# A change to a kernel

A Trainium2 kernel in Tile for eight cores. Each change is traced through the code before it is run; then its result is given, and at the end why.

## The inputs

From the reference program:

~~~python
kernel_name = 'mk_adaln_d1_jaxref_r8_e93e4c'
_drawn_inputs = setup_float32
def setup_float32(seed: int=0):
    np.random.seed(seed)
    _w = jnp.asarray
    def _L0_attn_setup():
        import jax, jax.numpy as jnp
        import numpy as np
        B, T, D = (4, 512, 128)
        EPS = 1e-06
        key = jax.random.key(0)
        ks = jax.random.split(key, 9)
        s = 0.02
        f32 = jnp.float32
        return {'x_seq': jax.random.normal(ks[0], (B, T, D), f32), 'W_q': jax.random.normal(ks[1], (D, D), f32) * s, 'b_q': jax.random.normal(ks[2], (D,), f32) * s, 'W_k': jax.random.normal(ks[3], (D, D), f32) * s, 'b_k': jax.random.normal(ks[4], (D,), f32) * s, 'W_v': jax.random.normal(ks[5], (D, D), f32) * s, 'b_v': jax.random.normal(ks[6], (D,), f32) * s, 'W_a': jax.random.normal(ks[7], (D, D), f32) * s, 'b_a': jax.random.normal(ks[8], (D,), f32) * s}
    _L0_attn_in = _L0_attn_setup()
    def _L0_ffn_setup():
        import jax, jax.numpy as jnp
        import numpy as np
        B, S, D, H, E, K = (4, 128, 128, 256, 8, 2)
        key = jax.random.key(0)
        ks = jax.random.split(key, 5)
        s = 0.02
        return {'x': jax.random.normal(ks[0], (B, S, D), jnp.float32), 'W1': jax.random.normal(ks[1], (E, H, D), jnp.float32) * s, 'b1': jnp.zeros((E, H), jnp.float32), 'W2': jax.random.normal(ks[2], (E, D, H), jnp.float32) * s, 'b2': jnp.zeros((E, D), jnp.float32), 'Wg': jax.random.normal(ks[3], (E, D), jnp.float32) * s, 'bg': jnp.zeros((E,), jnp.float32)}
    _L0_ffn_in = _L0_ffn_setup()
    _L0_c = _w((lambda *s: np.random.randn(*s).astype(np.float32) * 0.05)(16, 128))
    _L0_wmod = _w((lambda *s: np.random.randn(*s).astype(np.float32) * 0.05)(128, 6 * 128) * 128 ** (-0.5))
    _d = {'L0_attn_x_seq': _L0_attn_in['x_seq'], 'L0_attn_W_q': _L0_attn_in['W_q'], 'L0_attn_b_q': _L0_attn_in['b_q'], 'L0_attn_W_k': _L0_attn_in['W_k'], 'L0_attn_b_k': _L0_attn_in['b_k'], 'L0_attn_W_v': _L0_attn_in['W_v'], 'L0_attn_b_v': _L0_attn_in['b_v'], 'L0_attn_W_a': _L0_attn_in['W_a'], 'L0_attn_b_a': _L0_attn_in['b_a'], 'L0_ffn_W1': _L0_ffn_in['W1'], 'L0_ffn_b1': _L0_ffn_in['b1'], 'L0_ffn_W2': _L0_ffn_in['W2'], 'L0_ffn_b2': _L0_ffn_in['b2'], 'L0_ffn_Wg': _L0_ffn_in['Wg'], 'L0_ffn_bg': _L0_ffn_in['bg'], 'L0_c': _L0_c, 'L0_wmod': _L0_wmod}
    _x0 = _d['L0_attn_x_seq']
    _d['L0_attn_x_seq'] = jax.random.normal(jax.random.fold_in(jax.random.key(0), 1), (16, 256, 128), dtype=_x0.dtype)
    del _x0
    return _d
def setup_float32(seed=0):
    import zlib
    import numpy as np
    out = dict(_drawn_inputs(seed))
    spreads = {'L0_ffn_b1': (0.0, 0.8), 'L0_ffn_b2': (0.0, 0.456), 'L0_ffn_bg': (0.0, 0.717)}
    factors = {'L0_attn_W_q': 8.0,
     'L0_attn_b_q': 48.165,
     'L0_attn_W_k': 8.0,
     'L0_attn_b_k': 60.669,
     'L0_attn_W_v': 6.253,
     'L0_attn_b_v': 8.0,
     'L0_attn_W_a': 8.0,
     'L0_attn_b_a': 8.0,
     'L0_ffn_W1': 7.168,
     'L0_ffn_W2': 5.469,
     'L0_ffn_Wg': 3.318}
    for name, (base, spread) in spreads.items():
        noise = np.random.default_rng([zlib.crc32(name.encode()), seed]).standard_normal(out[name].shape)
        drawn = base * np.exp(spread * noise) if base else spread * noise
        out[name] = jnp.asarray(drawn.astype(out[name].dtype))
    for name, factor in factors.items():
        out[name] = (out[name] * factor).astype(out[name].dtype)
    return out
def setup_inputs():
    return {k: jnp.asarray(v).astype(jnp.bfloat16) for k, v in setup_float32(0).items()}
~~~

## The kernel

This version passes the check below. Lines that stand in the diff are not repeated here, as marked.

~~~python
# ... lines 1 to 3 stand in the diff
from concourse.libnrt import ArmIdentity, get_dma_mask_from_physical
F32 = mybir.dt.float32
BF16 = mybir.dt.bfloat16
U32 = mybir.dt.uint32
ALU = mybir.AluOpType
ACT = mybir.ActivationFunctionType
CORES = ("core_a", "core_b", "hbm")
NARMS = 128
def input_shard_spec():
    return {
        "L0_attn_x_seq": (CORES, None, None),
        "L0_c": (CORES, None),
        "L0_ffn_W1": (CORES, None, None),
        "L0_ffn_W2": (CORES, None, None),
    }
def chip_ranks(arm):
    base = arm.logical - arm.logical % 8
    got = {}
    for k in range(NARMS):
        a = ArmIdentity(k, n=NARMS)
# ... lines 24 to 42 stand in the diff
        return [sb.tile(shape, dt, name=f"{nm}{b}") for b in B]
    x = sb.tile([128, 2, 2, 128], BF16, name="x")
    cT = sb.tile([128, 2], BF16, name="cT")
    wmod = sb.tile([128, 768], BF16, name="wmod")
    wat = {n: sb.tile([128, 128], BF16, name="w" + n) for n in "akqv"}
    bat = {n: sb.tile([128, 1], BF16, name="b" + n) for n in "akqv"}
    w1 = sb.tile([128, 2, 128], BF16, name="w1")
    w2 = sb.tile([128, 256], BF16, name="w2")
    wg = sb.tile([128, 8], BF16, name="wg")
    b1 = sb.tile([128, 8, 2], BF16, name="b1")
    b2 = sb.tile([8, 128], BF16, name="b2")
    bgb = sb.tile([128, 8], BF16, name="bgb")
    sy.dma_start(out=x[:], in_=ins["L0_attn_x_seq"][:, :, :].rearrange("b (p j) d -> p b j d", j=2))
    sy.dma_start(out=cT[:], in_=ins["L0_c"][:, :].rearrange("b d -> d b"))
# ... lines 57 to 90 stand in the diff
    sc = pair([128, 512], BF16, "sc")
    every = pair([128, 8, 256], BF16, "every")
    wall = sb.tile([128, 8, 4, 128], BF16, name="wall")
# ... lines 94 to 361 stand in the diff
            for arm in tc.SwitchCoreId([mybir.EngineType.Pool], n=NARMS):
                ranks = chip_ranks(arm)
                me = arm.logical % 8
                dst = ranks[0]
                if me == 0:
                    total = sum(bin(get_dma_mask_from_physical(ranks[r].pa.phys, dst.pa.phys)).count("1")
                                for r in range(1, 8))
                    cc.wait_entry_barrier(synchronizes=[every[b][:]])
                    cc.wait_inc(recv, total, acquire=[every[b][:]])
                else:
                    cc.remote_dma(every[b][:, me, :], mine[b][:].rearrange("p j d -> p (j d)"),
                                  remote_sem=recv, pid=dst.pa.pnc, routing_id=dst.pa.rid,
                                  dma_engine_mask=get_dma_mask_from_physical(arm.pa.phys, dst.pa.phys))
# ... lines 375 to 419 stand in the diff
~~~

## The check

Each version is built for the chip and then run in the instruction-level simulator with its race detector on. The run must end, and the outputs must be finite and agree with the reference within bounds. A version can fail by a data race, a semaphore race, a deadlock, NaN or inf, wrong values, a read of memory that it has not written, or a refusal by the build. The simulator fills memory that was never written with NaN and refuses most reads of bytes that still belong to an earlier tile. Tile gives a tile its slot at its first write; tiles of one tag take their slots in the order in which the code first writes them, while other ready work may be reordered; a deadlock over slots is found when the kernel is built. The race detector takes semaphore waits and drains, with what follows from them, as order. Queue order serves between TensorE's matmuls and transposes, except in the row-tile case below; on another engine it does not order a compute instruction's write after an earlier compute instruction's read, whatever the distance. It also counts as data races, when nothing orders them, two engines on one PSUM bank and 32-partition quadrant, reads included; two matmuls from different row tiles of one tiling mode into one bank and quadrant; and two Pool instructions in which different Q7 cores both read or both write the same 16 partitions, the cores being counted from each operand's start partition. A wait on an engine's compute instruction covers its earlier compute instructions. Most reads of SBUF or PSUM bytes last written under another tensor's name are refused, padding included.

## Change 1, to the kernel above

~~~diff
--- before.py
+++ after.py
@@ -1,3 +1,4 @@
+from contextlib import ExitStack
 import concourse.bass as bass
 import concourse.tile as tile
 from concourse import mybir
@@ -24,19 +25,35 @@
         if base <= a.logical < base + 8:
             got[a.logical - base] = a
     return got
+ORDER = """
+fill.33 bna01.D sigc.A bna00.D bna10.D aga0.D bna11.D rra0.G silu3.D aga1.D pm.P rra1.G pw.P xn00.D xn01.D
+mod.D wT.A consts.G g2.D fill.1 ph0.P g1.D xn11.D g3.D xn10.D pT.P hT0.A g4.D dga0.D dga1.D ph1.P dgb00.G
+wmine.A pa0.P g5.D pkq0.P hT1.D A0.A dgb11.G pwv.P kT0.A eps0.D pkq1.P dgb01.G wvf.A pa1.P scan0.D qT0.A wgs.G
+fill.1 pv1.P kT1.A dgb10.G pv0.P wk0.D A1.A wgm.P b1f.G va0.A bcast.G eps1.D psc0.P va1.A kb.D scan1.D qT1.A
+mask0.D fill.4 pne0.P wk1.D pne1.P wgc.D num0.P psc1.P pgb.P den0.D mcp1.A x201.D x200.D bnb01.D mask1.G
+bnb00.D xT0.P gbb.A agb0.D wall.G num1.P xTc0.D rrb0.G den1.D fill.1 pl0.P x211.D x2g0.G xm01.D xm00.D lg0.D
+x210.D fill.3 ph20.P accx0.P mx00.D mx01.D x2g1.G bnb10.D h2b0.A ix01.D ix00.D dl0.D xT1.P bnb11.D ex0.A eq0.D
+z02.P agb1.D xTc1.A cm0.D z06.P rrb1.G comb0.D a020.A a021.D z00.P a060.A pct0.P a061.D xm10.D xm11.D z01.P
+a001.A y02.P a000.A z05.P a011.D a010.A y06.P a051.D z04.P a050.A y00.P combT0.A a041.D y01.P a040.A z03.P
+sc00.D ph21.P accb0.P a031.A z07.P h2b1.D pl1.P a030.A pp00.G a070.A a071.D y03.P lg1.D z11.P sc01.D acc00.P
+y07.P a110.A z14.P mx10.D a111.A z10.P sc03.D pp01.G y04.P a141.A y05.P a100.D a101.A pp03.G z15.P a140.A
+mx11.D acc01.P sc02.D y10.P a150.A y11.P dl1.D a151.A ix11.D y14.P pp02.G ix10.D eq1.D z13.P ex1.A z12.P cm1.D
+a130.A a131.D z17.P y15.P a121.A comb1.D a120.D acc02.P acc03.P a170.A z16.P sc10.D pct1.P a171.A y12.P a160.A
+mine0.D y13.P pp10.G a161.A sc12.D accx1.P combT1.A send0.G sc11.D y16.P accb1.P y17.P acc10.P acc11.P sc13.D
+acc12.P acc13.P mine1.D send1.G
+"""
 def kernel(tc, ins, outs):
     nc = tc.nc
     E = mybir.EngineType
     with (
         tc.tile_pool(name="sb", bufs=1) as sb,
-        tc.tile_pool(name="hp", bufs=4) as hp,
-        tc.tile_pool(name="psm", bufs=4, space=bass.MemoryType.PSUM) as psm,
-        tc.tile_pool(name="psw", bufs=2, space=bass.MemoryType.PSUM) as psw,
-        tc.tile_pool(name="psa", bufs=2, space=bass.MemoryType.PSUM) as psa,
+        tc.tile_pool(name="psm", bufs=3, space=bass.MemoryType.PSUM) as psm,
+        tc.tile_pool(name="psw", bufs=3, space=bass.MemoryType.PSUM) as psw,
+        tc.tile_pool(name="psa", bufs=1, space=bass.MemoryType.PSUM) as psa,
     ):
         with tc.manual_schedule(engines={E.PE, E.Activation, E.DVE, E.Pool}):
-            emit(tc, nc, ins, outs[0], sb, hp, psm, psw, psa)
-def emit(tc, nc, ins, out_d, sb, hp, psm, psw, psa):
+            emit(tc, nc, ins, outs[0], sb, psm, psw, psa)
+def emit(tc, nc, ins, out_d, sb, psm, psw, psa):
     v, s, g, pe, sy = nc.vector, nc.scalar, nc.gpsimd, nc.tensor, nc.sync
     B = range(2)
     def pair(shape, dt, nm):
@@ -57,34 +74,33 @@
     sy.dma_start(out=wmod[:], in_=ins["L0_wmod"][:, :])
     for n in "akq":
         sy.dma_start(out=wat[n][:], in_=ins[f"L0_attn_W_{n}"][:, :])
+    def bias(n):
+        sy.dma_start(out=bat[n][:], in_=ins[f"L0_attn_b_{n}"][:].unsqueeze(1))
+    bias("a")
     sy.dma_start(out=w1[:], in_=ins["L0_ffn_W1"][:, :, :].rearrange("e (p c) d -> p (e c) d", c=2))
     sy.dma_start(out=w2[:], in_=ins["L0_ffn_W2"][:, :, :].rearrange("e o h -> o (e h)"))
+    bias("k")
+    bias("q")
     sy.dma_start(out=wat["v"][:], in_=ins["L0_attn_W_v"][:, :])
-    for n in "akqv":
-        sy.dma_start(out=bat[n][:], in_=ins[f"L0_attn_b_{n}"][:].unsqueeze(1))
+    bias("v")
     sy.dma_start(out=wg[:], in_=ins["L0_ffn_Wg"][:, :].rearrange("e d -> d e"))
     sy.dma_start(out=bgb[:], in_=ins["L0_ffn_bg"][:].unsqueeze(0).to_broadcast([128, 8]))
     sy.dma_start(out=b1[:], in_=ins["L0_ffn_b1"][:, :].rearrange("e (p c) -> p e c", c=2))
     sy.dma_start(out=b2[:], in_=ins["L0_ffn_b2"][:, :])
+    dz = sb.tile([128, 128], BF16, name="dz")
+    v.memset(dz[:], 0.0)
     warm = sb.tile([1, 1], F32, name="warm")
-    v.memset(warm[:], 1.0)
-    s.activation(warm[:], warm[:], ACT.Sqrt)
-    epst = sb.tile([128, 1], F32, name="epst")
-    v.memset(epst[:], 1e-5)
+    v.memset(warm[:], 0.0)
+    s.activation(warm[:], warm[:], ACT.Sigmoid)
     idb = sb.tile([128, 128], BF16, name="idb")
     g.memset(idb[:], 0.0)
     g.affine_select(out=idb[:], in_=idb[:], compare_op=ALU.not_equal, fill=1.0, base=0,
                     pattern=[[-1, 128]], channel_multiplier=1)
-    ebase = sb.tile([128, 2, 2], F32, name="ebase")
-    v.memset(ebase[:, 0], 0.36787944117144233)
-    v.memset(ebase[:, 1], 2.718281828459045)
     moda = sb.tile([128, 6, 2], F32, name="moda")
     v.memset(moda[:], 0.0)
     v.memset(moda[:, 1:5:3, :], 1.0)
     mask = sb.tile([128, 384], BF16, name="mask")
-    v.memset(mask[:], 1.0)
-    onesb = sb.tile([1, 128], BF16, name="onesb")
-    v.memset(onesb[:], 1.0)
+    v.memset(mask[:, 256:384], 1.0)
     ones128 = sb.tile([128, 128], F32, name="ones128")
     v.memset(ones128[:], 1.0)
     va = pair([128, 2, 129], BF16, "va")
@@ -94,268 +110,350 @@
     for b in B:
         v.memset(va[b][:, :, 128:129], 1.0)
         v.memset(sc[b][:, 0:128], 0.0)
-    v.memset(every[0][:], 0.0)
+    zc = sb.tile([128, 1], F32, name="zc")
+    v.memset(zc[:], 0.0)
+    s.activation(every[0][:, 1:5].rearrange("p r f -> p (r f)"), zc[:].to_broadcast([128, 1024]), ACT.Copy)
     idf = sb.tile([128, 128], F32, name="idf")
-    g.memset(idf[:], 0.0)
-    g.affine_select(out=idf[:], in_=idf[:], compare_op=ALU.not_equal, fill=1.0, base=0,
-                    pattern=[[-1, 128]], channel_multiplier=1)
-    for o in (0, 128):
-        g.affine_select(out=mask[:, o:o + 128], in_=mask[:, o:o + 128], compare_op=ALU.is_ge, fill=0.0,
-                        base=0, pattern=[[1, 128]], channel_multiplier=-1)
     iot = sb.tile([128, 8], U32, name="iot")
-    g.iota(iot[:], pattern=[[1, 8]], base=0, channel_multiplier=0)
-    def ln_stats(src, nm):
-        st = sb.tile([128, 2, 6], F32, name="st" + nm)
-        mv = sb.tile([128, 2, 2], F32, name="mv" + nm)
-        rs = sb.tile([128, 2], F32, name="rs" + nm)
-        for j in B:
-            v.bn_stats(st[:, j, :], src[:, j, :])
-        for j in B:
-            v.bn_aggr(mv[:, j, :], st[:, j, :])
-        s.activation(rs[:], mv[:, :, 1], ACT.Sqrt, bias=epst[:])
-        return mv, rs
-    def ln_apply(dst, src, mv, rs):
-        v.reciprocal(rs[:], rs[:])
-        for j in B:
-            v.tensor_scalar(dst[:, j, :], src[:, j, :], mv[:, j, 0:1], rs[:, j:j + 1], ALU.subtract, ALU.mult)
-    sg = sb.tile([128, 2], F32, name="sg")
-    g.tensor_tensor(sg[:], ebase[:, 0], cT[:], ALU.pow)
-    g.memset(every[1][:], 0.0)
-    lnA = [ln_stats(x[:, 0], "a0")]
-    v.tensor_scalar(sg[:], sg[:], 1.0, None, ALU.add)
-    lnA.append(ln_stats(x[:, 1], "a1"))
-    v.reciprocal(sg[:], sg[:])
-    silu = sb.tile([128, 2], BF16, name="silu")
-    v.tensor_tensor(silu[:], sg[:], cT[:], ALU.mult)
-    pw = psw.tile([128, 3, 128], BF16, name="pw", tag="w")
-    for i, n in enumerate("akq"):
-        pe.transpose(pw[:, i, :], wat[n][:], idb[:])
-    wT = sb.tile([128, 3, 128], BF16, name="wT")
-    s.activation(wT[:], pw[:], ACT.Copy)
-    s.activation(warm[:], warm[:], ACT.Sigmoid)
-    pm = psa.tile([128, 6, 2], F32, name="pm", tag="a")
-    for j in range(6):
-        pe.matmul(pm[:, j, :], lhsT=wmod[:, j * 128:(j + 1) * 128], rhs=silu[:], start=True, stop=True)
-    mod = sb.tile([128, 6, 2], F32, name="mod")
+    epsr = sb.tile([1, 2, 129], F32, name="epsr")
+    v.memset(epsr[:], 0.0)
+    v.memset(epsr[:, :, 128:129], 1e-6)
+    onesf = sb.tile([1, 128], F32, name="onesf")
+    v.memset(onesf[:], 1.0)
+    v.memset(every[0][:, 5:8], 0.0)
+    g.memset(every[1][:, 1:8], 0.0)
+    bank = psa.tile([128, 512], F32, name="bank", tag="a")
     xn = pair([128, 2, 128], BF16, "xn")
     hT = pair([128, 256], BF16, "hT")
-    ph = [psm.tile([128, 2, 128], BF16, name="ph", tag="m") for b in B]
-    for b in B:
-        ln_apply(xn[b], x[:, b], *lnA[b])
-        if b == 0:
-            v.tensor_tensor(mod[:], pm[:], moda[:], ALU.add)
-        for j in B:
-            pe.transpose(ph[b][:, j, :], xn[b][:, j, :], idb[:])
-    for b in B:
-        v.tensor_scalar(hT[b][:].rearrange("d (p j) -> d j p", j=2), ph[b][:], mod[:, 1, b:b + 1], mod[:, 0, b:b + 1],
-                        ALU.mult, ALU.add)
-    pT = psw.tile([128, 4, 128], BF16, name="pT", tag="w")
-    w2v = w2[:].rearrange("o (p c) -> o c p", c=2)
-    for c in B:
-        pe.transpose(pT[:, c, :], w1[:, c, :], idb[:])
-        pe.transpose(pT[:, 2 + c, :], w2v[:, c, :], idb[:])
+    A = pair([128, 256], F32, "A")
+    kq = [pair([128, 256], BF16, "kT"), pair([128, 256], BF16, "qT")]
+    G = pair([128, 256], F32, "G")
+    wk = pair([128, 256], BF16, "wk")
+    x2 = pair([128, 2, 128], F32, "x2")
+    x2g = pair([128, 2, 128], F32, "x2g")
+    xTc = pair([128, 256], F32, "xTc")
+    rd = pair([128, 2], F32, "rd")
+    xm = pair([128, 2, 128], BF16, "xm")
+    h2b = pair([128, 256], BF16, "h2b")
+    lg = pair([128, 2, 8], F32, "lg")
+    mx = pair([128, 2, 8], F32, "mx")
+    ix = pair([128, 2, 8], U32, "ix")
+    dl = pair([128, 2, 2], F32, "dl")
+    tw = pair([128, 2, 2], F32, "tw")
+    eq = pair([128, 2, 2, 8], F32, "eq")
+    comb = pair([128, 2, 8], F32, "comb")
+    combT = pair([8, 256], BF16, "combT")
+    mine = pair([128, 2, 128], BF16, "mine")
+    st = [pair([128, 2, 6], F32, "sta"), pair([128, 2, 6], F32, "stb")]
+    mv = [pair([128, 2, 2], F32, "mva"), pair([128, 2, 2], F32, "mvb")]
+    rs = [pair([128, 2], F32, "rsa"), pair([128, 2], F32, "rsb")]
+    he = {(b, e): sb.tile([128, 2, 256], BF16, name=f"he{b}{e}") for b in B for e in range(8)}
+    pd = {(b, q): sb.tile([128, 2, 2, 128], BF16, name=f"pd{b}{q}") for b in B for q in range(4)}
+    pp = {(b, q): sb.tile([128, 2, 128], BF16, name=f"pp{b}{q}") for b in B for q in range(4)}
+    gbb = sb.tile([128, 2, 2, 128], F32, name="gbb")
+    mod = sb.tile([128, 6, 2], F32, name="mod")
+    wT = sb.tile([128, 3, 128], BF16, name="wT")
     wmine = sb.tile([128, 4, 128], BF16, name="wmine")
+    wv = sb.tile([128, 256], BF16, name="wv")
+    sg = sb.tile([128, 2], F32, name="sg")
+    silu = sb.tile([128, 2], BF16, name="silu")
+    wgs = sb.tile([128, 4, 8], F32, name="wgs")
+    wgc = sb.tile([128, 2, 8], F32, name="wgc")
+    kb = sb.tile([128, 2, 8], F32, name="kb")
+    b1f = sb.tile([128, 8, 2], F32, name="b1f")
     gate = sb.tile([128, 4, 2], F32, name="gate")
     sgn = sb.tile([128, 2, 2], F32, name="sgn")
     gm = sb.tile([128, 2, 2], F32, name="gm")
-    gv = mod[:, 2::3, :]
-    g.tensor_scalar(sgn[:], gv, 0.0, 2.0, ALU.is_ge, ALU.mult)
-    g.tensor_scalar(sgn[:], sgn[:], -1.0, None, ALU.add)
-    g.tensor_tensor(gm[:], gv, sgn[:], ALU.mult)
-    g.tensor_scalar(gm[:], gm[:], 0.25, None, ALU.max)
-    g.tensor_tensor(gate[:, 0:2, :], gm[:], sgn[:], ALU.mult)
-    A = pair([128, 256], F32, "A")
-    kT = pair([128, 256], BF16, "kT")
-    qT = pair([128, 256], BF16, "qT")
-    G = pair([128, 256], F32, "G")
-    wk = pair([128, 256], BF16, "wk")
-    pa = [None, None]
-    pkq = [None, None]
-    for b in B:
-        pa[b] = psm.tile([128, 256], F32, name="pa", tag="m")
-        pe.matmul(pa[b][:], lhsT=wT[:, 0, :], rhs=hT[b][:], start=True, stop=True)
-        s.activation(A[b][:], pa[b][:], ACT.Sigmoid, bias=bat["a"][:])
-    for b in B:
-        pkq[b] = psm.tile([128, 2, 256], F32, name="pkq", tag="m")
-        for i in B:
-            pe.matmul(pkq[b][:, i, :], lhsT=wT[:, 1 + i, :], rhs=hT[b][:], start=True, stop=True)
-    s.activation(kT[0][:], pkq[0][:, 0, :], ACT.Relu, bias=bat["k"][:])
-    s.activation(wmine[:], pT[:], ACT.Copy)
-    s.activation(qT[0][:], pkq[0][:, 1, :], ACT.Relu, bias=bat["q"][:])
-    s.activation(kT[1][:], pkq[1][:, 0, :], ACT.Relu, bias=bat["k"][:])
-    s.activation(qT[1][:], pkq[1][:, 1, :], ACT.Relu, bias=bat["q"][:])
-    def decay(b):
-        v.tensor_scalar(A[b][:], A[b][:], 1e-6, None, ALU.add)
-        rv = A[b][:, ::-1]
-        v.tensor_tensor_scan(G[b][:, ::-1], rv, rv, 1.0, ALU.mult, ALU.bypass)
     dga = sb.tile([128, 2, 128], BF16, name="dga")
     dgb = sb.tile([128, 2, 2, 128], F32, name="dgb")
-    for b in B:
-        v.tensor_scalar(dga[:, b, :], idb[:], gate[:, 0, b:b + 1], None, ALU.mult)
-    dgaf = dga[:].rearrange("p b d -> p (b d)")
-    pwv = psw.tile([128, 512], F32, name="pwv", tag="w")
-    pe.matmul(pwv[:, 0:256], lhsT=wat["v"][:], rhs=dgaf, start=True, stop=True)
-    pe.matmul(pwv[0:1, 256:512], lhsT=bat["v"][:], rhs=dgaf, start=True, stop=True)
-    wv = sb.tile([128, 256], BF16, name="wv")
-    bvr = sb.tile([1, 256], BF16, name="bvr")
-    s.activation(wv[:], pwv[:, 0:256], ACT.Copy)
-    s.activation(bvr[:], pwv[0:1, 256:512], ACT.Copy)
-    decay(0)
-    v.tensor_tensor(wk[0][:], kT[0][:], G[0][:], ALU.mult)
-    decay(1)
-    v.reciprocal(gate[:, 2:4, :], gate[:, 0:2, :])
-    for i in B:
-        for b in B:
-            g.tensor_scalar(dgb[:, i, b, :], idf[:], gate[:, 1 + 2 * i, b:b + 1], None, ALU.mult)
-    with tc.collective(replica_groups=[list(range(8))], shared_outs=[wall[:]], sems=1) as cc:
-        inc = cc.remote_dma_broadcast_einops(wall[:].rearrange("p e k d -> p e (k d)"),
-                                             wmine[:].rearrange("p k d -> p (k d)"), remote_sem=cc.sems[0],
-                                             repeat="R p f -> S p R f")
-        cc.wait_inc(cc.sems[0], inc, acquire=[wall[:]])
-    psc = [None, None]
-    pn = [None, None]
-    x2 = pair([128, 2, 128], F32, "x2")
-    rd = pair([128, 2], F32, "rd")
-    def scores(b):
-        psc[b] = psm.tile([128, 384], F32, name="psc", tag="m")
-        pe.matmul(psc[b][:, 0:128], lhsT=wk[b][:, 128:256], rhs=qT[b][:, 128:256], start=True, stop=True)
-        pe.matmul(psc[b][:, 128:384], lhsT=wk[b][:, 0:128], rhs=qT[b][:], start=True, stop=True)
-    def values(b):
-        pv = psm.tile([128, 2, 128], F32, name="pv", tag="m")
-        bs = slice(b * 128, (b + 1) * 128)
-        for k in B:
-            pe.matmul(pv[:, k, :], lhsT=hT[b][:, k * 128:(k + 1) * 128], rhs=wv[:, bs], start=True, stop=False)
-            pe.matmul(pv[:, k, :], lhsT=onesb[:], rhs=bvr[:, bs], start=False, stop=True)
-        s.activation(va[b][:, :, 0:128], pv[:], ACT.Copy)
-    def masked(b):
-        v.tensor_tensor(sc[b][:, 128:512], psc[b][:], mask[:], ALU.mult)
-    def numer(b):
-        pn[b] = psm.tile([128, 2, 129], F32, name="pn", tag="m")
+    acc = bank[:, 0:256]
+    acc3 = acc.rearrange("p (j d) -> p j d", j=2)
+    gv = mod[:, 2::3, :]
+    P = {}
+    ops = {}
+    def op(f):
+        ops[f.__name__] = f
+        return f
+    def flat(t):
+        return t.rearrange("p j d -> p (j d)")
+    def to(en, dst, src):
+        if en is s:
+            s.activation(dst, src, ACT.Copy)
+        else:
+            en.tensor_copy(dst, src)
+    def affine(en, dst, src, scale, shift):
+        if en is s:
+            s.activation(dst, src, ACT.Identity, scale=scale, bias=shift)
+        else:
+            en.tensor_scalar(dst, src, scale, shift, ALU.mult, ALU.add)
+    def fill(n):
+        for _ in range(n):
+            pe.matmul(bank[:, 256:384], lhsT=dz[:], rhs=dz[:], start=True, stop=True)
+    @op
+    def sigc(en):
+        s.activation(sg[:], cT[:], ACT.Sigmoid)
+    @op
+    def silu3(en):
+        v.tensor_tensor(silu[:], sg[:], cT[:], ALU.mult)
+    @op
+    def pm(en):
+        P["pm"] = psa.tile([128, 6, 2], F32, name="pm", tag="s")
+        for j in range(6):
+            pe.matmul(P["pm"][:, j, :], lhsT=wmod[:, j * 128:(j + 1) * 128], rhs=silu[:], start=True, stop=True)
+    ops["mod"] = lambda en: v.tensor_tensor(mod[:], P["pm"][:], moda[:], ALU.add)
+    ops["g1"] = lambda en: v.tensor_scalar(sgn[:], gv, 0.0, 2.0, ALU.is_ge, ALU.mult)
+    ops["g2"] = lambda en: v.scalar_tensor_tensor(gm[:], gv, -1.0, gv, ALU.mult, ALU.max)
+    ops["g3"] = lambda en: v.tensor_scalar(gm[:], gm[:], 0.25, None, ALU.max)
+    ops["g4"] = lambda en: v.scalar_tensor_tensor(gate[:, 0:2, :], sgn[:], -1.0, gm[:], ALU.add, ALU.mult)
+    ops["g5"] = lambda en: v.reciprocal(gate[:, 2:4, :], gate[:, 0:2, :])
+    @op
+    def consts(en):
+        g.memset(idf[:], 0.0)
+        g.affine_select(out=idf[:], in_=idf[:], compare_op=ALU.not_equal, fill=1.0, base=0,
+                        pattern=[[-1, 128]], channel_multiplier=1)
+        for o in (0, 128):
+            g.affine_select(out=mask[:, o:o + 128], in_=ones128[:], compare_op=ALU.is_ge, fill=0.0,
+                            base=0, pattern=[[1, 128]], channel_multiplier=-1)
+        g.iota(iot[:], pattern=[[1, 8]], base=0, channel_multiplier=0)
+    @op
+    def pw(en):
+        P["pw"] = psw.tile([128, 3, 128], BF16, name="pw", tag="w")
+        for i, n in enumerate("akq"):
+            pe.transpose(P["pw"][:, i, :], wat[n][:], idb[:])
+    ops["wT"] = lambda en: s.activation(wT[:], P["pw"][:], ACT.Copy)
+    @op
+    def pwv(en):
+        P["pwv"] = psw.tile([128, 256], F32, name="pwv", tag="w")
+        pe.matmul(P["pwv"][:], lhsT=wat["v"][:], rhs=flat(dga[:]), start=True, stop=True)
+    ops["wvf"] = lambda en: s.activation(wv[:], P["pwv"][:], ACT.Copy)
+    @op
+    def pT(en):
+        P["pT"] = psw.tile([128, 4, 128], BF16, name="pT", tag="w")
+        w2v = w2[:].rearrange("o (p c) -> o c p", c=2)
+        for c in B:
+            pe.transpose(P["pT"][:, c, :], w1[:, c, :], idb[:])
+            pe.transpose(P["pT"][:, 2 + c, :], w2v[:, c, :], idb[:])
+    ops["wmine"] = lambda en: to(en, wmine[:], P["pT"][:])
+    gather = ExitStack()
+    @op
+    def bcast(en):
+        cc = P["cc"] = gather.enter_context(
+            tc.collective(replica_groups=[list(range(8))], shared_outs=[wall[:]], sems=1))
+        P["inc"] = cc.remote_dma_broadcast_einops(wall[:].rearrange("p e k d -> p e (k d)"),
+                                                  wmine[:].rearrange("p k d -> p (k d)"), remote_sem=cc.sems[0],
+                                                  repeat="R p f -> S p R f")
+    def wall_arrived(en):
+        P["cc"].wait_inc(P["cc"].sems[0], P["inc"], acquire=[wall[:]])
+        gather.close()
+    ops["wall"] = wall_arrived
+    ops["wgs"] = lambda en: g.tensor_tensor(
+        wgs[:], wg[:].unsqueeze(1).to_broadcast([128, 4, 8]),
+        mod[:, 3:5, :].rearrange("p k b -> p (k b)").unsqueeze(2).to_broadcast([128, 4, 8]), ALU.mult)
+    @op
+    def wgm(en):
+        P["wgm"] = psa.tile([128, 4, 8], F32, name="wgm", tag="s")
+        pe.matmul(flat(P["wgm"][:]), lhsT=ones128[:], rhs=flat(wgs[:]), start=True, stop=True)
+    ops["wgc"] = lambda en: v.scalar_tensor_tensor(wgc[:], P["wgm"][:, 2:4, :], -1.0 / 128, wgs[:, 2:4, :], ALU.mult,
+                                                   ALU.add)
+    ops["kb"] = lambda en: v.tensor_tensor(kb[:], P["wgm"][:, 0:2, :], bgb[:].unsqueeze(1).to_broadcast([128, 2, 8]),
+                                           ALU.add)
+    ops["b1f"] = lambda en: g.tensor_copy(b1f[:], b1[:])
+    @op
+    def pgb(en):
+        P["pgb"] = psa.tile([128, 4, 128], F32, name="pgb", tag="s")
+        pe.matmul(flat(P["pgb"][:]), lhsT=ones128[:], rhs=dgb[:].rearrange("p i b d -> p (i b d)"), start=True,
+                  stop=True)
+    ops["gbb"] = lambda en: s.activation(gbb[:], P["pgb"][:].rearrange("p (i b) d -> p i b d", i=2), ACT.Copy)
+    def norm(dst, src, k, b, j):
+        return lambda en: en.tensor_scalar(dst[:, j, :], src[:, j, :], mv[k][b][:, j, 0:1], rs[k][b][:, j:j + 1],
+                                           ALU.subtract, ALU.mult)
+    def aggr(k, b):
+        def f(en):
+            for j in B:
+                v.bn_aggr(mv[k][b][:, j, :], st[k][b][:, j, :])
+        return f
+    def rstd(k, b):
+        return lambda en: g.tensor_scalar(rs[k][b][:], mv[k][b][:, :, 1], 1e-5, -0.5, ALU.add, ALU.pow)
+    def batch(b):
+        def bop(f):
+            ops[f.__name__ + str(b)] = f
+            return f
         for j in B:
-            pe.matmul(pn[b][:, j, :], lhsT=sc[b][:, 256 + j:512:2], rhs=va[b][:, 0, :], start=True, stop=False)
-            pe.matmul(pn[b][:, j, :], lhsT=sc[b][:, j:256:2], rhs=va[b][:, 1, :], start=False, stop=True)
-    def resid(b):
-        v.tensor_scalar(rd[b][:], pn[b][:, :, 128], 1e-6, None, ALU.add)
-        v.reciprocal(rd[b][:], rd[b][:])
+            ops[f"bna{b}{j}"] = lambda en, j=j: v.bn_stats(st[0][b][:, j, :], x[:, b, j, :])
+            ops[f"xn{b}{j}"] = norm(xn[b], x[:, b], 0, b, j)
+            ops[f"bnb{b}{j}"] = lambda en, j=j: v.bn_stats(st[1][b][:, j, :], x2[b][:, j, :])
+            ops[f"xm{b}{j}"] = norm(xm[b], x2[b], 1, b, j)
+        ops[f"aga{b}"] = aggr(0, b)
+        ops[f"rra{b}"] = rstd(0, b)
+        ops[f"agb{b}"] = aggr(1, b)
+        ops[f"rrb{b}"] = rstd(1, b)
+        @bop
+        def ph(en):
+            P["ph", b] = psm.tile([128, 2, 128], BF16, name="ph", tag="m")
+            for j in B:
+                pe.transpose(P["ph", b][:, j, :], xn[b][:, j, :], idb[:])
+        ops[f"hT{b}"] = lambda en: affine(en, hT[b][:].rearrange("d (p j) -> d j p", j=2), P["ph", b][:],
+                                          mod[:, 1, b:b + 1], mod[:, 0, b:b + 1])
+        @bop
+        def pa(en):
+            P["pa", b] = psm.tile([128, 256], F32, name="pa", tag="m")
+            pe.matmul(P["pa", b][:], lhsT=wT[:, 0, :], rhs=hT[b][:], start=True, stop=True)
+        ops[f"A{b}"] = lambda en: s.activation(A[b][:], P["pa", b][:], ACT.Sigmoid, bias=bat["a"][:])
+        @bop
+        def pkq(en):
+            P["pkq", b] = psm.tile([128, 2, 256], F32, name="pkq", tag="m")
+            for i in B:
+                pe.matmul(P["pkq", b][:, i, :], lhsT=wT[:, 1 + i, :], rhs=hT[b][:], start=True, stop=True)
+        for i, n in enumerate("kq"):
+            ops[f"{n}T{b}"] = lambda en, i=i, n=n: s.activation(kq[i][b][:], P["pkq", b][:, i, :], ACT.Relu,
+                                                                bias=bat[n][:])
+        ops[f"eps{b}"] = lambda en: en.tensor_scalar(A[b][:], A[b][:], 1e-6, None, ALU.add)
+        @bop
+        def scan(en):
+            rv = A[b][:, ::-1]
+            v.tensor_tensor_scan(G[b][:, ::-1], rv, rv, 1.0, ALU.mult, ALU.bypass)
+        ops[f"wk{b}"] = lambda en: en.tensor_tensor(wk[b][:], kq[0][b][:], G[b][:], ALU.mult)
+        @bop
+        def pv(en):
+            P["pv", b] = psw.tile([128, 2, 128], F32, name="pv", tag="w")
+            bs = slice(b * 128, (b + 1) * 128)
+            for k in B:
+                pe.matmul(P["pv", b][:, k, :], lhsT=hT[b][:, k * 128:(k + 1) * 128], rhs=wv[:, bs], start=True,
+                          stop=False)
+                pe.matmul(P["pv", b][:, k, :], lhsT=bat["v"][:].to_broadcast([128, 128]), rhs=dga[:, b, :],
+                          start=False, stop=True)
+        ops[f"va{b}"] = lambda en: s.activation(va[b][:, :, 0:128], P["pv", b][:], ACT.Copy)
+        @bop
+        def psc(en):
+            p = P["psc", b] = psm.tile([128, 384], F32, name="psc", tag="m")
+            q = kq[1][b]
+            pe.matmul(p[:, 0:128], lhsT=wk[b][:, 128:256], rhs=q[:, 128:256], start=True, stop=True)
+            pe.matmul(p[:, 128:384], lhsT=wk[b][:, 0:128], rhs=q[:], start=True, stop=True)
+        @bop
+        def mcp(en):
+            s.activation(sc[b][:, 128:512], P["psc", b][:], ACT.Copy)
+        @bop
+        def mask_(en):
+            if en is v:
+                v.tensor_tensor(sc[b][:, 128:512], P["psc", b][:], mask[:], ALU.mult)
+            else:
+                d = sc[b][:, 128:384].rearrange("p (k t) -> p k t", k=2)
+                g.affine_select(out=d, in_=d, compare_op=ALU.is_ge, fill=0.0, base=0, pattern=[[0, 2], [1, 128]],
+                                channel_multiplier=-1)
+        ops[f"mask{b}"] = ops.pop(f"mask_{b}")
+        @bop
+        def pne(en):
+            P["pn", b] = psm.tile([128, 2, 129], F32, name="pn", tag="m")
+            pe.matmul(flat(P["pn", b][:]), lhsT=onesf[:], rhs=flat(epsr[:]), start=True, stop=False)
+        @bop
+        def num(en):
+            for j in B:
+                p = P["pn", b][:, j, :]
+                pe.matmul(p, lhsT=sc[b][:, 256 + j:512:2], rhs=va[b][:, 0, :], start=False, stop=False)
+                pe.matmul(p, lhsT=sc[b][:, j:256:2], rhs=va[b][:, 1, :], start=False, stop=(j == 1))
+        ops[f"den{b}"] = lambda en: v.reciprocal(rd[b][:], P["pn", b][:, :, 128])
         for j in B:
-            v.scalar_tensor_tensor(x2[b][:, j, :], pn[b][:, j, 0:128], rd[b][:, j:j + 1], x[:, b, j, :],
-                                   ALU.mult, ALU.add)
-    lnB = [None, None]
-    xm = pair([128, 2, 128], F32, "xm")
-    ph2 = [None, None]
-    h2b = pair([128, 256], BF16, "h2b")
-    h2f = pair([128, 256], F32, "h2f")
-    comb = pair([128, 2, 8], F32, "comb")
-    combT = pair([8, 256], BF16, "combT")
-    def ln2_tr(b):
-        ph2[b] = psm.tile([128, 2, 128], F32, name="ph2", tag="m")
+            ops[f"x2{b}{j}"] = lambda en, j=j: v.scalar_tensor_tensor(
+                x2[b][:, j, :], P["pn", b][:, j, 0:128], rd[b][:, j:j + 1], x[:, b, j, :], ALU.mult, ALU.add)
+        @bop
+        def ph2(en):
+            P["ph2", b] = psm.tile([128, 2, 128], BF16, name="ph2", tag="m")
+            for j in B:
+                pe.transpose(P["ph2", b][:, j, :], xm[b][:, j, :], idb[:])
+        ops[f"h2b{b}"] = lambda en: affine(en, h2b[b][:], flat(P["ph2", b][:]), mod[:, 4, b:b + 1],
+                                           mod[:, 3, b:b + 1])
+        @bop
+        def xT(en):
+            P["xT", b] = psm.tile([128, 2, 128], F32, name="xT", tag="m")
+            for j in B:
+                pe.transpose(P["xT", b][:, j, :], x2[b][:, j, :], idf[:])
+        ops[f"xTc{b}"] = lambda en: to(en, xTc[b][:], flat(P["xT", b][:]))
+        @bop
+        def pl(en):
+            P["pl", b] = psa.tile([128, 2, 8], F32, name="pl", tag="s")
+            for j in B:
+                pe.matmul(P["pl", b][:, j, :], lhsT=xTc[b][:, j * 128:(j + 1) * 128], rhs=wgc[:, b, :], start=True,
+                          stop=True)
+        def logits(en):
+            for j in B:
+                v.scalar_tensor_tensor(lg[b][:, j, :], P["pl", b][:, j, :], rs[1][b][:, j:j + 1], kb[:, b, :],
+                                       ALU.mult, ALU.add)
+        ops[f"lg{b}"] = logits
         for j in B:
-            pe.transpose(ph2[b][:, j, :], xm[b][:, j, :], idf[:])
-        h2v = ph2[b][:].rearrange("d j p -> d (j p)")
-        s.activation(h2b[b][:], h2v, ACT.Identity, scale=mod[:, 4, b:b + 1], bias=mod[:, 3, b:b + 1])
-        v.tensor_scalar(h2f[b][:], h2v, mod[:, 4, b:b + 1], mod[:, 3, b:b + 1], ALU.mult, ALU.add)
-    wgT = sb.tile([128, 8], F32, name="wgT")
-    b1f = sb.tile([128, 8, 2], F32, name="b1f")
-    values(0)
-    scores(0)
-    values(1)
-    s.activation(warm[:], warm[:], ACT.Sqrt)
-    masked(0)
-    v.tensor_tensor(wk[1][:], kT[1][:], G[1][:], ALU.mult)
-    numer(0)
-    scores(1)
-    resid(0)
-    lnB[0] = ln_stats(x2[0], "b0")
-    masked(1)
-    numer(1)
-    ln_apply(xm[0], x2[0], *lnB[0])
-    ln2_tr(0)
-    resid(1)
-    v.tensor_copy(wgT[:], wg[:])
-    v.tensor_copy(b1f[:], b1[:])
-    lnB[1] = ln_stats(x2[1], "b1")
-    pl = [None, None]
-    lg = pair([128, 2, 8], F32, "lg")
-    mx = pair([128, 2, 8], F32, "mx")
-    ix = pair([128, 2, 8], U32, "ix")
-    dl = pair([128, 2], F32, "dl")
-    tw = pair([128, 2, 2], F32, "tw")
-    ex = pair([128, 2], F32, "ex")
-    eq = pair([128, 2, 2, 8], F32, "eq")
-    def logits(b):
-        pl[b] = psm.tile([128, 2, 8], F32, name="pl", tag="m")
-        for j in B:
-            pe.matmul(pl[b][:, j, :], lhsT=h2f[b][:, j * 128:(j + 1) * 128], rhs=wgT[:], start=True, stop=True)
-    def top2(b):
-        v.tensor_tensor(lg[b][:], pl[b][:], bgb[:].unsqueeze(1).to_broadcast([128, 2, 8]), ALU.add)
-        for j in B:
-            v.max(mx[b][:, j, :], lg[b][:, j, :])
-        v.tensor_tensor(dl[b][:], mx[b][:, :, 1], mx[b][:, :, 0], ALU.subtract)
-        g.tensor_tensor(ex[b][:], ebase[:, 1], dl[b][:], ALU.pow)
-        for j in B:
-            v.max_index(ix[b][:, j, :], mx[b][:, j, :], lg[b][:, j, :])
-        v.tensor_tensor(eq[b][:], iot[:].unsqueeze(1).unsqueeze(1).to_broadcast([128, 2, 2, 8]),
-                        ix[b][:, :, 0:2].unsqueeze(3).to_broadcast([128, 2, 2, 8]), ALU.is_equal)
-    def combine(b):
-        v.tensor_scalar(tw[b][:, :, 0], ex[b][:], 1.0, None, ALU.add)
-        v.reciprocal(tw[b][:, :, 0], tw[b][:, :, 0])
-        v.tensor_tensor(tw[b][:, :, 1], tw[b][:, :, 0], ex[b][:], ALU.mult)
-        v.tensor_tensor(eq[b][:], eq[b][:], tw[b][:].unsqueeze(3).to_broadcast([128, 2, 2, 8]), ALU.mult)
-        v.tensor_tensor(comb[b][:], eq[b][:, :, 0, :], eq[b][:, :, 1, :], ALU.add)
-    def combine_tr(b):
-        pct = psm.tile([8, 256], F32, name="pct", tag="m")
-        for j in B:
-            pe.transpose(pct[:, j * 128:(j + 1) * 128], comb[b][:, j, :], idf[:])
-        s.activation(combT[b][:], pct[:], ACT.Copy)
-    gbb = sb.tile([128, 2, 2, 128], F32, name="gbb")
-    pgb = psa.tile([128, 4, 128], F32, name="pgb", tag="a")
-    def gate_rows():
-        pe.matmul(pgb[:].rearrange("p i d -> p (i d)"), lhsT=ones128[:],
-                  rhs=dgb[:].rearrange("p i b d -> p (i b d)"), start=True, stop=True)
-        s.activation(gbb[:], pgb[:].rearrange("p (i b) d -> p i b d", i=2), ACT.Copy)
-    mine = pair([128, 2, 128], BF16, "mine")
-    x2g = pair([128, 2, 128], F32, "x2g")
-    acc = [None, None]
-    pz, he, py, pd = {}, {}, {}, {}
-    ON_DVE = (1, 4)
-    def z(b, e):
-        pz[b, e] = psm.tile([128, 2, 256], F32, name="pz", tag="m")
-        for c in B:
-            pe.matmul(pz[b, e][:, c, :], lhsT=wall[:, e, c, :], rhs=h2b[b][:], start=True, stop=True)
-    def act(b, e):
-        he[b, e] = hp.tile([128, 2, 256], BF16, name="he")
-        for c in B:
-            if e in ON_DVE:
-                v.tensor_scalar(he[b, e][:, c, :], pz[b, e][:, c, :], b1f[:, e, c:c + 1], 0.0, ALU.add, ALU.max)
-            else:
-                s.activation(he[b, e][:, c, :], pz[b, e][:, c, :], ACT.Relu, bias=b1f[:, e, c:c + 1])
-    def y(b, e):
-        i = e % 2
-        if i == 0:
-            py[b, e // 2] = psw.tile([128, 2, 2, 128], F32, name="py", tag="w")
-        for j in B:
+            ops[f"mx{b}{j}"] = lambda en, j=j: v.max(mx[b][:, j, :], lg[b][:, j, :])
+            ops[f"ix{b}{j}"] = lambda en, j=j: v.max_index(ix[b][:, j, :], mx[b][:, j, :], lg[b][:, j, :])
+        ops[f"dl{b}"] = lambda en: v.tensor_tensor(dl[b][:], mx[b][:, :, 0:2], mx[b][:, :, 1::-1], ALU.subtract)
+        ops[f"ex{b}"] = lambda en: s.activation(tw[b][:], dl[b][:], ACT.Sigmoid)
+        ops[f"eq{b}"] = lambda en: v.tensor_tensor(eq[b][:], iot[:].unsqueeze(1).unsqueeze(1).to_broadcast([128, 2, 2, 8]),
+                                                   ix[b][:, :, 0:2].unsqueeze(3).to_broadcast([128, 2, 2, 8]),
+                                                   ALU.is_equal)
+        ops[f"cm{b}"] = lambda en: v.tensor_tensor(eq[b][:], eq[b][:],
+                                                   tw[b][:].unsqueeze(3).to_broadcast([128, 2, 2, 8]), ALU.mult)
+        ops[f"comb{b}"] = lambda en: v.tensor_tensor(comb[b][:], eq[b][:, :, 0, :], eq[b][:, :, 1, :], ALU.add)
+        @bop
+        def pct(en):
+            P["pct", b] = psa.tile([8, 256], F32, name="pct", tag="s")
+            for j in B:
+                pe.transpose(P["pct", b][:, j * 128:(j + 1) * 128], comb[b][:, j, :], idf[:])
+        ops[f"combT{b}"] = lambda en: s.activation(combT[b][:], P["pct", b][:], ACT.Copy)
+        for i in B:
+            ops[f"dgb{b}{i}"] = lambda en, i=i: g.tensor_scalar(dgb[:, i, b, :], idf[:],
+                                                                gate[:, 1 + 2 * i, b:b + 1], None, ALU.mult)
+        ops[f"dga{b}"] = lambda en: en.tensor_scalar(dga[:, b, :], idb[:], gate[:, 0, b:b + 1], None, ALU.mult)
+        ops[f"x2g{b}"] = lambda en: g.tensor_tensor(
+            x2g[b][:], x2[b][:], gbb[:, 1, b:b + 1, :].to_broadcast([128, 2, 128]), ALU.mult)
+        ops[f"accx{b}"] = lambda en: pe.matmul(acc, lhsT=idf[:], rhs=flat(x2g[b][:]), start=True, stop=False)
+        @bop
+        def accb(en):
+            for j in B:
+                pe.matmul(acc3[:, j, :], lhsT=combT[b][:, j * 128:(j + 1) * 128], rhs=b2[:], start=False, stop=False)
+        def expert(e):
+            def z(en):
+                P["z", b, e] = psm.tile([128, 2, 256], F32, name="pz", tag="m")
+                for c in B:
+                    pe.matmul(P["z", b, e][:, c, :], lhsT=wall[:, e, c, :], rhs=h2b[b][:], start=True, stop=True)
+            def act(c):
+                def f(en):
+                    zc_ = P["z", b, e][:, c, :]
+                    bias1 = b1f[:, e, c:c + 1]
+                    if en is s:
+                        s.activation(he[b, e][:, c, :], zc_, ACT.Relu, bias=bias1)
+                    else:
+                        v.tensor_scalar(he[b, e][:, c, :], zc_, bias1, 0.0, ALU.add, ALU.max)
+                return f
+            def y(en):
+                i = e % 2
+                if ("y", b, e // 2) not in P:
+                    P["y", b, e // 2] = psw.tile([128, 2, 2, 128], F32, name="py", tag="w")
+                for j in B:
+                    for c in B:
+                        pe.matmul(P["y", b, e // 2][:, i, j, :], lhsT=he[b, e][:, c, j * 128:(j + 1) * 128],
+                                  rhs=wall[:, e, 2 + c, :], start=(c == 0), stop=(c == 1))
+            ops[f"z{b}{e}"] = z
             for c in B:
-                pe.matmul(py[b, e // 2][:, i, j, :], lhsT=he[b, e][:, c, j * 128:(j + 1) * 128],
-                          rhs=wall[:, e, 2 + c, :], start=(c == 0), stop=(c == 1))
-    def scale(b, q):
-        pd[b, q] = hp.tile([128, 2, 2, 128], BF16, name="pd")
-        cv = comb[b][:, :, 2 * q:2 * q + 2].rearrange("p j e -> p e j")
-        v.tensor_tensor(pd[b, q][:], py[b, q][:], cv.unsqueeze(3).to_broadcast([128, 2, 2, 128]), ALU.mult)
-    def fold_x2(b):
-        g.tensor_tensor(x2g[b][:], x2[b][:], gbb[:, 1, b:b + 1, :].to_broadcast([128, 2, 128]), ALU.mult)
-    def acc_first(b):
-        acc[b] = psa.tile([128, 2, 128], F32, name="acc", tag="a")
-        pe.matmul(acc[b][:].rearrange("p j d -> p (j d)"), lhsT=idf[:], rhs=x2g[b][:].rearrange("p j d -> p (j d)"),
-                  start=True, stop=False)
-    def acc_b2(b):
-        for j in B:
-            pe.matmul(acc[b][:, j, :], lhsT=combT[b][:, j * 128:(j + 1) * 128], rhs=b2[:], start=False, stop=False)
-    def acc_pd(b, q):
-        for i in B:
-            pe.matmul(acc[b][:].rearrange("p j d -> p (j d)"), lhsT=idb[:],
-                      rhs=pd[b, q][:, i].rearrange("p j d -> p (j d)"), start=False, stop=(q == 3 and i == 1))
+                ops[f"a{b}{e}{c}"] = act(c)
+            ops[f"y{b}{e}"] = y
+        for e in range(8):
+            expert(e)
+        def combine(q):
+            def scale(en):
+                cv = comb[b][:, :, 2 * q:2 * q + 2].rearrange("p j e -> p e j")
+                v.tensor_tensor(pd[b, q][:], P["y", b, q][:], cv.unsqueeze(3).to_broadcast([128, 2, 2, 128]), ALU.mult)
+            def add(en):
+                g.tensor_tensor(pp[b, q][:], pd[b, q][:, 0], pd[b, q][:, 1], ALU.add)
+            def gather_(en):
+                parts = [pp[b, q][:]] if f"pp{b}{q}" in issued else [pd[b, q][:, i] for i in B]
+                for i, part in enumerate(parts):
+                    pe.matmul(acc, lhsT=idb[:], rhs=flat(part), start=False, stop=(q == 3 and i == len(parts) - 1))
+            ops[f"sc{b}{q}"] = scale
+            ops[f"pp{b}{q}"] = add
+            ops[f"acc{b}{q}"] = gather_
+        for q in range(4):
+            combine(q)
+        ops[f"mine{b}"] = lambda en: v.tensor_tensor(mine[b][:], acc3,
+                                                     gbb[:, 0, b:b + 1, :].to_broadcast([128, 2, 128]), ALU.mult)
+        ops[f"send{b}"] = lambda en: send(b)
     def send(b):
-        v.tensor_tensor(mine[b][:], acc[b][:], gbb[:, 0, b:b + 1, :].to_broadcast([128, 2, 128]), ALU.mult)
         with tc.collective(replica_groups=[list(range(8))], shared_outs=[every[b][:]], sems=1,
                            alternate_barrier_sems=True) as cc:
             recv = cc.sems[0]
@@ -375,45 +473,14 @@
         ov = out_d[:, :, :].rearrange("(r b) (p j) d -> b p r (j d)", b=2, j=2)[b]
         sy.dma_start(out=ov[:, 1:8, :], in_=every[b][:, 1:8, :])
         sy.dma_start(out=ov[:, 0, :], in_=mine[b][:].rearrange("p j d -> p (j d)"))
-    gate_rows()
-    fold_x2(0)
-    z(0, 0)
-    z(0, 1)
-    act(0, 0)
-    act(0, 1)
-    logits(0)
-    top2(0)
-    ln_apply(xm[1], x2[1], *lnB[1])
-    ln2_tr(1)
-    combine(0)
-    fold_x2(1)
-    z(0, 2)
-    acc_first(0)
-    seq = [(b, e) for b in B for e in range(8)]
-    for n, (b, e) in enumerate(seq):
-        if n + 2 < 16 and n > 0:
-            z(*seq[n + 2])
-        if n + 2 < 16:
-            act(*seq[n + 2])
-        y(b, e)
-        if e % 2 == 1:
-            scale(b, e // 2)
-        if e % 2 == 0 and e > 0:
-            acc_pd(b, e // 2 - 1)
-        if b == 0:
-            if e == 1:
-                logits(1)
-                top2(1)
-            if e == 2:
-                combine_tr(0)
-            if e == 3:
-                combine(1)
-                acc_b2(0)
-            if e == 4:
-                combine_tr(1)
-        elif e == 1:
-            acc_first(1)
-            acc_b2(1)
-        if e == 7:
-            acc_pd(b, 3)
-            send(b)
+    for b in B:
+        batch(b)
+    issued = set()
+    engines = {"P": pe, "A": s, "D": v, "G": g}
+    for word in ORDER.split():
+        name, en = word.split(".")
+        if name == "fill":
+            fill(int(en))
+        else:
+            ops[name](engines[en])
+            issued.add(name)
~~~

### Trace

1. Hunks in order.
 - Imports: `ExitStack` is added.
 - `ORDER` and pools: `hp` goes. `psm` has 3 slots of tag "m", `psw` 3 of "w", and `psa` 1 each of "a" and "s".
 - DMAs: the bias loads move between other loads.
 - Constants: `dz`, `zc`, `epsr`, `onesf`. `every[0]` is zeroed at 1:5 on ACT and 5:8 on DVE, `every[1]` at 1:8 on Pool.
 - Body: every step becomes a named op issued in `ORDER`. `bank` holds `acc` (0:256) and the fill target (256:384).
 - Arithmetic: sigmoid and Pool `pow` replace sqrt and exp, router weights are centred, the denominator's eps comes from a matmul, and the wall collective stays open from `bcast` to `wall`.
 - `send`: the `mine` product moves to its own op.

2. PSUM space. 3 + 3 + 1 + 1 = 8 banks. The largest tiles, `bank`, `pkq`, `pz`, `py` and `pgb`, are 512 fp32, 2048 bytes each, and `pn` is 258 fp32 = 1032 bytes. All fit.

3. Can tag "m" deadlock with three slots? First writes go ph0, ph1, pa0 | pkq0, pkq1, pa1 | psc0, pne0, pne1 | psc1, xT0, ph20 | xT1, z02, z06 | z00, z01, z05 | z04, z03, ph21 | z07, z11, z14 | z10, z15, z13 | z12, z17, z16.
 It is enough that each follows the last reader of the tile three places back.
 xT0 follows `x200.D`, ph20 follows `x210.D`, and xT1 follows `mcp1.A`. z00 follows `xTc1.A`; ph21 follows `a050.A`; z07 follows `a040.A`; z11 follows `a030.A`; z14 follows `h2b1.D`. z13 follows `a140.A`, z17 follows `a151.D`, and z16 follows `a131.D`. No allocation waits on a later word.

4. Tag "w": pw, pT, pwv, pv1, pv0, then py for (0,1), (0,3), (0,0), (0,2), (1,0), (1,2), (1,1), (1,3). `y00` is the third live py, after `va0` and `va1`. `y04` follows `sc01.D`, `y10` follows `sc03.D`, `y14` follows `sc00.D`, `y12` follows `sc02.D`, and `y16` follows `sc10.D`.
 Tag "s": pm, wgm, pgb, pl0, pct0, pl1, pct1. Their last readers `mod`, `wgc`, `gbb`, `lg0`, `combT0` and `lg1` each precede the next. Both tags run through.

5. Does a fill wipe the open accumulation? `fill` uses `start=True` in the bank of `acc`. The Trainium skill's PSUM page says this clears the written-bits of the whole bank on the quadrants written. The fills are 33, 1, 1, 4, 1 and 3; the last stands in `fill.3 ph20.P accx0.P`. No fill follows `accx0`, so the group accx0, accb0, acc00 to acc03 stays intact. `mine0.D` comes before `accx1.P`, which reopens the bank, and TensorE matmuls complete in program order.

6. `pn`: `pne` writes all 258 columns with `start=True`, and every `num` matmul uses `start=False`, so it adds. `epsr` holds 1e-6 at column 128, so `den` inverts sum + 1e-6. `stop` is set only for j = 1; the page says it has no observable effect on hardware. `y` groups finish c = 0, 1 before the next start in the bank, and `pv` groups likewise.

7. Two engines on one PSUM bank. `a020.A a021.D` read one `pz` on ACT and DVE, where even reads collide. Both name the same tile, and Tile serialises a same-bank pair of engines within a tensor. `mask1.G` would be illegal on PSUM, but that branch reads `sc[b]`, filled by `mcp1.A`. The other Pool operands (`wgs`, `b1f`, `dgb`, `x2g`, `pp`, `rs`) are in SBUF.

8. Reads before writes. `dgb11.G` and `dgb01.G` need `gate[:, 3]` and follow `g5.D`; `dgb00.G` follows `g4.D` and `consts.G`. All four precede `pgb.P`. `mask0.D` reads columns 0:256 from `consts` and 256:384 from the memset.
 `wall.G` precedes `z02.P`. `combT0.A` precedes `accb0.P`, and `combT1.A` precedes `accb1.P`. `acc00` to `acc03` and `acc10` follow their `pp`; acc11, acc12 and acc13 use `pd`, after sc11, sc12 and sc13. All 16 `z`, 32 `a` and 16 `y` words are there, each `y` after both of its `a`. `every[b][:, 0]` is no longer zeroed; the output DMA reads `every[b][:, 1:8, :]` and takes row 0 from `mine`. Nothing unwritten is read.

9. Late-bound loop names? `batch(b)`, `expert(e)` and `combine(q)` bind by call; the j and i lambdas carry defaults. Each word finds its own operands.

10. Arithmetic.
 - Gate: `g2` gives |gv|, `g3` floors it at 0.25, and `g4` gives (2·[gv≥0] − 1)·max(|gv|, 0.25).
 - Top two: `dl` = (m0−m1, m1−m0), so the sigmoid is the two-way softmax.
 - Router: `wgc` subtracts the mean of the scaled weight, so rs·Σx2·wgc + kb equals the logit of the normalised row. `wgs` index k·2+b puts shift in 0:2 and scale in 2:4, as used.
 - Value bias: Σ bv[k]·dga[k,d] = bv[d]·gate[d].
 - `mask1`: t − p ≥ 0 on two 128-wide blocks, the same triangles.
 Router inputs stay fp32. The extra bf16 roundings in `xm` and `pp` are ordinary in size.

11. Collectives. `bcast` leaves its context open while `mask1.G` and other engines run. `wall_arrived` waits for `P["inc"]` with `acquire=[wall[:]]`, then closes it. Whether the context admits other work is not printed; the same one semaphore and count are used. `send0.G` blocks core 0's Pool, but the only later Pool word is `send1.G`, and `pp10.G` precedes both. The barrier still names `every[b][:]`, covering the zeroing on all engines. The core switch is not altered.

12. Space: `he` 16 KiB, `pd` 8 KiB, `pp` 4 KiB per partition; the whole with the rest is far under the limit. The stationary broadcast of `bat["v"]` has column step 0, inside the range the TensorE page gives even for fast weight load.

13. Weighing. No certain fault was found. The riskiest access is the fill beside `acc`, closed by `fill.3 ph20.P accx0.P` being the last fill. The open collective context is the residual doubt. The forecast is a pass.

Verdict before the run: it passes the check (chance of passing: 78 in 100).

### Result

The version was refused by the build.

~~~text
AssertionError: tensor_scalar on nc.gpsimd: op0=add and op1=pow must each be one of bypass, add, subtract, mult, max, min, is_equal, is_gt, is_ge, is_le, is_lt, the Pool engine's TENSOR_SCALAR op set (neuron-cc: NCC_IXCG966 "Instruction engine check failed (Pool)"; a bit-vector op pair is a Vector-engine-only form there, NCC_IBIR766). not_equal and the bit-vector ops run on nc.vector.tensor_scalar; divide, pow, mod and abs_max on neither engine's tensor_scalar
~~~

## Trying a fix

The message refuses `tensor_scalar` on nc.gpsimd with op0=add and op1=pow: pow is not in Pool's TENSOR_SCALAR set, nor in `nc.vector.tensor_scalar`. The only printed line with that pair is in `rstd`, `g.tensor_scalar(rs[k][b][:], mv[k][b][:, :, 1], 1e-5, -0.5, ALU.add, ALU.pow)`. The change put it in place of the Sqrt activation and reciprocal; `rra0.G` is its first use, and `rra1`, `rrb0` and `rrb1` share it. A repair has to give (variance + 1e-5)^-0.5 without a scalar pow. The kernel before the change built with Pool's `g.tensor_tensor(..., ALU.pow)` and with a one-op Pool add. An add followed by a tensor pow against a tile of -0.5 keeps the work on Pool and needs no Sqrt table. The other printed Pool `tensor_scalar`, in `dgb`, uses mult.

~~~diff
--- before.py
+++ after.py
@@ -113,4 +113,6 @@
     zc = sb.tile([128, 1], F32, name="zc")
     v.memset(zc[:], 0.0)
+    mhalf = sb.tile([128, 2], F32, name="mhalf")
+    v.memset(mhalf[:], -0.5)
     s.activation(every[0][:, 1:5].rearrange("p r f -> p (r f)"), zc[:].to_broadcast([128, 1024]), ACT.Copy)
     idf = sb.tile([128, 128], F32, name="idf")
@@ -274,5 +276,8 @@
         return f
     def rstd(k, b):
-        return lambda en: g.tensor_scalar(rs[k][b][:], mv[k][b][:, :, 1], 1e-5, -0.5, ALU.add, ALU.pow)
+        def f(en):
+            g.tensor_scalar(rs[k][b][:], mv[k][b][:, :, 1], 1e-5, None, ALU.add)
+            g.tensor_tensor(rs[k][b][:], rs[k][b][:], mhalf[:], ALU.pow)
+        return f
     def batch(b):
         def bop(f):
~~~

Both replacement forms built on Pool before the change, and all three operands of the pow are fp32 [128, 2] tiles in SBUF. `mhalf` holds 8 bytes per partition and is written before any op is issued; Tile orders the add, the pow and the readers on DVE. The refusal came at the first `rra0.G`, so everything later in `ORDER` is still unbuilt, above all the collective left open from `bcast` to `wall`. That is the main risk. Chance of passing: 72 in 100.

The patched version passed the check.

The run confirms that the build accepts an add followed by a tensor `pow` on Pool and that the outputs stay within bounds. The collective left open from `bcast` to `wall` passed as well. The patched version was not run on a chip. The patch cures the fault for the check. It gives up only the single-instruction form: each `rstd` now issues two Pool instructions. No other printed place needs mending.

## Why change 1 failed

The rule comes from the message: an ALU op must be in the set of the instruction form on its engine, and `pow` is in the set of neither engine's `tensor_scalar`, so moving the call to DVE would not have helped. Before the change the step used ACT's Sqrt and a Vector reciprocal, and Pool met `pow` only in `tensor_tensor`, as in `g.tensor_tensor(sg[:], ebase[:, 0], cT[:], ALU.pow)`.

On a chip. The build refuses this version, so no program exists and nothing reaches a chip.

The trace in hindsight. Step 7 lists `rs` among the Pool operands and checks only that they are in SBUF; it never asks whether the op pair is legal. Step 1 had noted that sigmoid and Pool `pow` replace sqrt and exp, yet step 10 checked the arithmetic of gate, top two and router and skipped `rstd`. That a legal memory makes a legal instruction was assumed. The printed code gave a sign: the kernel before the change ran `pow` on Pool only through `tensor_tensor`, with a slice of the tile `ebase` as base, while its Pool `tensor_scalar` calls used `is_ge`, `mult`, `add` and `max`. The new call is the only `tensor_scalar` with `pow` in either text. The sign was a hint, not proof.

Step 3 names `a151.D` as the last reader that z17 follows, where `ORDER` has `a151.A`; the slot order is not affected. Step 9's late-binding check holds. Step 11 says that `wall_arrived` waits, but by default `cc.wait_inc` executes nothing and holds no engine: this core's later reads and writes of the buffers in `acquire=` wait for the count. The same holds for the `cc.wait_inc` in `send`, so that call does not block core 0's Pool. Step 11's doubt about the collective left open did not come true, since the patched version keeps it open and passed.

To carry over. When a change moves arithmetic into a new instruction form, check each ALU op against that form on that engine: `pow` passes in a Pool `tensor_tensor` and is refused in `tensor_scalar` on Pool and Vector alike.
